# Two-hop relation-aware graph attention over edges sorted by head node

A Trainium2 kernel in raw Bass, and a series of changes to it. Each change is traced through the code, then its result is given.

The first part sorts the edges by head node: the Vector engine (DVE) compares head bits into one-hots, the PE counts and ranks 404 groups of eight columns with matmuls, and Pool scatters the records by DMA to their sorted places. Two hops then walk 26 chunks of 16 groups. Pool gathers the tail rows, the PE picks out head terms through a one-hot matmul, the DVE adds them and forms scores and scans a running maximum per head, and ACT takes the exponential. The weighted sums of a chunk follow one chunk later: the PE accumulates each half group into a window in banks[2] or banks[3], and the DVE adds that window into `acc`. Every engine runs its own program, and the order between engines comes from counting semaphores, many with thresholds computed from the group or chunk number.

## The inputs

The reference program's inputs, by name, type and shape:

~~~text
x: float32 [12500, 64]
src: int32 [412500]
dst: int32 [412500]
edge_type_50: int32 [412500]
edge_weight: float32 [412500]
L0_gnn_beta: float32 [1]
L0_gnn_eps: float32 [1]
L1_gnn_relation_emb: float32 [50, 64]
L1_gnn_fc_w: float32 [64, 128]
L1_gnn_fc_b: float32 [64]
~~~

## The kernel

This version passes the check below. Parts that the changes do not touch are left out, as marked.

~~~python
import numpy as np
import concourse.bass as bass
from concourse import mybir
from contextlib import ExitStack
F32 = mybir.dt.float32
BF16 = mybir.dt.bfloat16
I32 = mybir.dt.int32
ALU = mybir.AluOpType
ACT = mybir.ActivationFunctionType
AX = mybir.AxisListType
P = 128
NODES, D = 12500, 64
EDGES = 412500
RELS = 50
HEAD_TILES = -(-NODES // P)
LAST_NODES = NODES - (HEAD_TILES - 1) * P
PER_PART = -(-EDGES // P)
LAST_PART = EDGES - (P - 1) * PER_PART
GROUP = 8
PAIRS = GROUP // 2
HALF = GROUP // 2
TAB = 7
TAB_STEPS = HEAD_TILES // TAB
assert TAB * TAB_STEPS == HEAD_TILES and TAB_STEPS % 2 == 0
UNROLL = 2
DEPTH = 4
IN_GROUPS = -(-PER_PART // (GROUP * DEPTH)) * DEPTH
IN_TILES = IN_GROUPS * GROUP
BLOCKS = -(-(PER_PART + HEAD_TILES) // P)
TILES = BLOCKS * P
GROUPS = TILES // GROUP
POSITIONS = TILES * P
CHUNK_GROUPS = P // GROUP
CHUNKS = BLOCKS
HOP_STEPS = 28
HOP_ASKS = 6
TABLE = HEAD_TILES * P
ROW = 128
W0 = D + 2
WINDOW = HALF * W0
NEG = -1.5e38
LEAKY = 0.2
OUT_OF_BOUNDS = float(1 << 20)
def at_least(engine, sem, value):
    if isinstance(value, int) and value <= 0:
        return
    engine.wait_ge(sem, value)
def rounds(engine, count, body):
    body(0)
    with engine.Fori(1, count - 1) as i:
        body(i)
    body(count - 1)
def build(nc, x_d, src_d, dst_d, type_d, weight_d, beta_d, eps_d, rel_d, fcw_d, fcb_d, out_d):
    def dram(name, shape, dt=F32):
        return nc.dram_tensor(name, shape, dt, kind="Internal").ap()
# ... lines 56 to 63 left out
    with ctx:
        def sb(name, shape, dt=F32):
            return ctx.enter_context(nc.sbuf_tensor(name, shape, dt))
        def bank(name):
            return ctx.enter_context(nc.psum_tensor(name, [P, 512], F32))
        def sem(name):
            return ctx.enter_context(nc.semaphore(name))
# ... lines 71 to 99 left out
        A_TAIL, A_TYPE, A_HL, A_WT, A_EM, A_NS = (n * TILES for n in range(6))
        A_TJ = A_NS + TILES + 4
        A_ACC = A_TJ + TILES
        A_P = A_ACC + (HEAD_TILES + HALF - 1) * W0
        A_V = A_P + HEAD_TILES * RELS
        A_T = A_V + HEAD_TILES * D
        A_END = A_T + HEAD_TILES * D
        arena = sb("arena", [P, A_END])
        def part(at, size, dt=F32):
            v = arena[:, at:at + size]
            return v if dt == F32 else v.bitcast(dt)
# ... lines 111 to 128 left out
        S_REC = A_ACC
        S_STG = S_REC + 4 * IN_TILES
        S_LO = S_STG + IN_TILES
        S_HI = S_LO + IN_TILES // 2
# ... lines 133 to 174 left out
        back = [take(GROUP * D) for _ in range(DEPTH)]
        oh_t = [take(GROUP * P) for _ in range(2)]
        type_oh = [take(GROUP * RELS) for _ in range(2)]
        zed = take(GROUP * RELS)
        assert at <= A_END
        idx8_all = sb("idx8", [P, DEPTH * GROUP], I32)
        idx8 = [idx8_all[:, n * GROUP:(n + 1) * GROUP] for n in range(DEPTH)]
        reset2 = part(A_WT, TILES)
        after2 = part(A_EM, TILES)
        reset_min = sb("reset_min", [P, CHUNKS])
        after_min = sb("after_min", [P, CHUNKS])
        idx_c = sb("idx_c", [P, P], I32)
        hl_c = sb("hl_c", [P, P], BF16)
        hl_s = sb("hl_s", [P, P], BF16)
        type_c = sb("type_c", [P, P])
        e_c = sb("e_c", [P, P])
        wt_c = sb("wt_c", [P, P])
        leaky = sb("leaky", [P, P])
        scan_y = sb("scan_y", [P, P])
        scan_z = sb("scan_z", [P, P])
# ... lines 195 to 279 left out
        IN_ROUNDS = IN_GROUPS // UNROLL
        RANK_ROUNDS = IN_GROUPS // DEPTH
        GATHER_ROUNDS = GROUPS // DEPTH
        ROUNDS = GROUPS // UNROLL
# ... lines 284 to 294 left out
        factor_row = rows1[:, 4 * P + 8:5 * P + 8]
        def chunk_loop(engine, body, last):
            body(0)
            body(1)
            with engine.Fori(2, CHUNKS - 1) as c:
                body(c)
            for c in range(CHUNKS - 1, last):
                body(c)
        def is_chunk(c, *which):
            return isinstance(c, int) and c in which
        @block.sync
        def _(sp):
            sp.dma_start(params[:, 0:1], beta_d[:].unsqueeze(0).to_broadcast([P, 1])).then_inc(loaded, 16)
            sp.dma_start(params[:, 1:2], eps_d[:].unsqueeze(0).to_broadcast([P, 1])).then_inc(loaded, 16)
            sp.dma_start(fcw_sb[:], fcw_d).then_inc(loaded, 16)
            sp.dma_start(fcwb[:, D:D + 1], fcb_d[:].unsqueeze(1)).then_inc(loaded, 16)
            sp.dma_start(rel_sb[:], rel_d).then_inc(loaded, 16)
            for n, (col, view) in enumerate([(src_d, stage_i), (dst_d, stage_i), (type_d, stage_i), (weight_d, stage_f)]):
                sp.wait_ge(stage_free, n + 1)
                sp.dma_start(view[0:P - 1, 0:PER_PART],
                             col[0:(P - 1) * PER_PART].rearrange("(p j) -> p j", p=P - 1)).then_inc(stage_in, 16)
                sp.dma_start(view[P - 1:P, 0:LAST_PART],
                             col[(P - 1) * PER_PART:EDGES].unsqueeze(0)).then_inc(stage_in, 16)
            sp.wait_ge(blank_ready, 2)
            sp.dma_start(sorted_d.rearrange("(p j) f -> p (j f)", p=P), blank).then_inc(blank_done, 16)
            sp.wait_ge(tile_i_ready, 1)
            sp.dma_start(tile_of_d.rearrange("(r k) -> r k", k=BLOCKS), tile_i).then_inc(tile_saved, 16)
            sp.wait_ge(tile_saved, 16)
            sp.dma_start(tile_of, tile_of_d.unsqueeze(0)).then_inc(tile_loaded, 16)
            for k in range(DEPTH):
                sp.wait_ge(scattered[k], 16 * GROUP * RANK_ROUNDS)
# ... lines 326 to 328 left out
            for n in range(2):
                sp.dma_start(flags_d[n].rearrange("(r c) -> r c", r=P), same[:, n:n + TILES]).then_inc(flags_out, 16)
            def load_nodes(view3, table, n_ready, whole=True):
                sp.wait_ge(node_ready, n_ready)
                if whole:
# ... lines 334 to 350 left out
            for p in (1, 2):
# ... lines 352 to 355 left out
                def hop_chunk(c):
                    for g in range(CHUNK_GROUPS):
                        ahead, kb = (g + 2) // CHUNK_GROUPS, (g + 2) % DEPTH
                        if not (is_chunk(c, 0) and not ahead) and not (is_chunk(c, CHUNKS) and ahead):
                            grp = CHUNK_GROUPS * (c - 1) + g + 2
                            times = CHUNK_GROUPS // DEPTH * (c - 1 + ahead) + (g + 2) % CHUNK_GROUPS // DEPTH
                            sp.wait_ge(kept[p][kb], 16 * (times + 1))
                            sp.sem_inc(moves_begun, 1)
                            at_least(sp, scaled[p], grp - DEPTH + 1)
                            sp.sem_inc(moves_begun, 1)
                            sp.dma_start(back[kb], rows_d[bass.ds(grp * P, P), :]).then_inc(back_in[p][kb], 16)
                        if not is_chunk(c, CHUNKS):
                            grp, k = CHUNK_GROUPS * c + g, g % DEPTH
                            sp.wait_ge(gathered[p][k], 16 * GROUP * (CHUNK_GROUPS // DEPTH * c + g // DEPTH + 1))
                            sp.sem_inc(moves_begun, 1)
                            sp.dma_start(rows_d[bass.ds(grp * P, P), :].rearrange("p (s d) -> p s d", d=D),
                                         rows[k].rearrange("p (s r) -> p s r", r=ROW)[:, :, 0:D]).then_inc(kept[p][k], 16)
# ... lines 373 to 384 left out
        def _(pool):
            g = g_ = nc.gpsimd
            steps = [0]
            def link(ins):
                steps[0] += 1
                ins.then_inc(pool_step, 1)
                pool.wait_ge(pool_step, steps[0])
            def diagonal(out, base):
                link(g.memset(out[:], 0.0))
                link(g.affine_select(out=out[:], in_=out[:], compare_op=ALU.not_equal, fill=1.0, base=base,
                                     pattern=[[-1, P]], channel_multiplier=1))
# ... lines 396 to 412 left out
            def scatter_round(i):
                for k in range(DEPTH):
                    pool.wait_ge(dest_ready, DEPTH * i + k + 1)
                    pool.sem_inc(lot_begun, 1)
                    for s in range(GROUP):
# ... lines 418 to 437 left out
                def hop_chunk(c):
                    for g in range(CHUNK_GROUPS):
                        grp, k = CHUNK_GROUPS * c + g, g % DEPTH
                        if g % (CHUNK_GROUPS // 2) == 0:
                            pool.wait_ge(idx_ready[p], 2 * c + g // (CHUNK_GROUPS // 2) + 1)
                        at_least(pool, score_done[p], grp - DEPTH + 1)
                        at_least(pool, kept[p][k], 16 * (CHUNK_GROUPS // DEPTH * c + g // DEPTH))
                        pool.sem_inc(lot_begun, 1)
                        for s in range(GROUP):
                            g_.indirect_dma_start(
                                out=rows[k][:, s * ROW:(s + 1) * ROW], out_offset=None, in_=hop_d,
                                in_offset=bass.IndirectOffsetOnAxis(ap=idx_c[:, g * GROUP + s:g * GROUP + s + 1], axis=0),
                            ).then_inc(gathered[p][k], 16)
                chunk_loop(pool, hop_chunk, CHUNKS)
        def flip_from(n, k):
            src, dst, linear = flips[n]
            return src.rearrange("p (r k) -> p k r", k=BLOCKS)[:, k, :] if linear else src[:, k * P:(k + 1) * P]
# ... lines 455 to 460 left out
        FLIP_STEPS = len(flip_lots)
# ... lines 462 to 482 left out
            def flip(n):
                for m, (k, count) in enumerate(flip_lots):
                    act.wait_ge(flip_mm, FLIP_STEPS * n + m + 1)
                    a.copy(flip_to(n, k, count),
                           flip_banks[m % 2][:, 0:count * P].rearrange("p (k r) -> p k r", k=count)).then_inc(flipped, 1)
# ... lines 488 to 525 left out
                def hop_chunk(c):
                    if not is_chunk(c, 0):
                        for g in range(CHUNK_GROUPS):
                            grp, k, b = CHUNK_GROUPS * (c - 1) + g, g % DEPTH, g % 2
                            act.wait_ge(back_in[p][k], 16 * (CHUNK_GROUPS // DEPTH * (c - 1) + g // DEPTH + 1))
                            act.wait_ge(rhs_ready[p], grp + 1)
                            for s in range(GROUP):
                                ins = a.activation(rhs[b][:, s * W0:s * W0 + D], back[k][:, s * D:(s + 1) * D],
                                                   ACT.Copy, scale=rhs[b][:, s * W0 + D:s * W0 + D + 1])
                            ins.then_inc(scaled[p], 1)
                    if not is_chunk(c, CHUNKS):
                        act.wait_ge(exp_ask[p], c + 1)
                        a.activation(expo[:], expo[:], ACT.Exp).then_inc(exp_done[p], 1)
# ... lines 539 to 541 left out
        def _(dve):
# ... lines 543 to 549 left out
            def link(ins):
                steps[0] += 1
                ins.then_inc(dve_step, 1)
                dve.wait_ge(dve_step, steps[0])
            def ask():
                asked[0] += 1
                dve.sem_inc(to_pe, 1)
                dve.wait_ge(from_pe, asked[0])
# ... lines 558 to 561 left out
            def flip():
                flips_asked[0] += 1
                dve.sem_inc(flip_ready, 1)
                dve.wait_ge(flipped, FLIP_STEPS * flips_asked[0])
            def node_step():
                dve.sem_inc(node_ready, 1)
# ... lines 568 to 573 left out
            for n in range(4):
# ... lines 575 to 579 left out
                dve.wait_ge(stage_in, 32 * (n + 1))
                link(v.tensor_copy(rec[:, :, n], stage_f if n == 3 else stage_i))
                if n == 0:
                    link(v.tensor_single_scalar(half_i, stage_i, 127, ALU.bitwise_and))
                    link(v.tensor_copy(lo_bf, half_i))
                    link(v.tensor_single_scalar(half_i, stage_i, 7, ALU.arith_shift_right))
                    link(v.tensor_copy(hi_bf, half_i))
            link(v.memset(blank, 0.0))
            link(v.memset(blank.rearrange("p (j f) -> p j f", f=4)[:, :, 0], -1.0))
# ... lines 589 to 592 left out
            link(v.tensor_copy(fcwa[:, 0:D], fcw_sb[:, 0:D]))
            ask()
            link(v.tensor_copy(relT[:], banks[7][0:D, 0:RELS]))
            ask()
            link(v.tensor_copy(ab[:], banks[7][0:D + 1, 0:2 * RELS]))
            dve.wait_ge(blank_done, 16)
            def one_hots(b, first):
                lo = v.tensor_tensor(oh_lo[b].rearrange("p (s c) -> p s c", s=GROUP),
                                     iota_bf[:].unsqueeze(1).to_broadcast([P, GROUP, P]),
                                     lo_bf[:, bass.ds(first, GROUP)].unsqueeze(2).to_broadcast([P, GROUP, P]),
                                     ALU.is_equal)
                hi = v.tensor_tensor(oh_hi[b].rearrange("p (s c) -> p s c", s=GROUP),
                                     iota_bf[:, 0:HEAD_TILES].unsqueeze(1).to_broadcast([P, GROUP, HEAD_TILES]),
                                     hi_bf[:, bass.ds(first, GROUP)].unsqueeze(2).to_broadcast([P, GROUP, HEAD_TILES]),
                                     ALU.is_equal)
                return lo, hi
            def hist_round(i):
                for b in range(2):
                    grp = 2 * i + b
                    at_least(dve, hist_mm, grp - 1)
                    lo, hi = one_hots(b, grp * GROUP)
                    hi.then_inc(hist_oh, 1)
            rounds(dve, IN_ROUNDS, hist_round)
            dve.wait_ge(hist_mm, IN_GROUPS + 1)
            link(v.tensor_copy(hist, banks[6][:, 0:HEAD_TILES]))
            ask()
            link(v.tensor_scalar(tiles_i, banks[7][:, 0:HEAD_TILES], 127.0, None, ALU.add))
            link(v.tensor_single_scalar(tiles_i, tiles_i, 7, ALU.arith_shift_right))
# ... lines 621 to 630 left out
            dve.sem_inc(to_pe, 1)
            def prepare_rank(i, k):
                grp, b = DEPTH * i + k, k % 2
                at_least(dve, scattered[k], 16 * GROUP * i)
                v.tensor_copy(rec8[k].rearrange("p (s f) -> p s f", f=4),
                              rec[:, bass.ds(grp * GROUP, GROUP), :]).then_inc(rec_ready, 1)
                at_least(dve, queried, PAIRS * (grp - 1))
                lo, hi = one_hots(b, grp * GROUP)
                hi.then_inc(oh_ready, 1)
            def rank(grp, k):
                b = k % 2
                dve.wait_ge(rec_ready, grp + 1)
                dve.wait_ge(oh_ready, grp + 1)
                at_least(dve, rank_step, 3 * grp)
                for h in range(2):
                    dve.wait_ge(hb_ready, 2 * grp + h + 1)
                    at_least(dve, rank_read, 2 * grp)
                    for s in range(4 * h, 4 * h + 4):
                        width = P * (1 + s % 2)
                        ins = v.scalar_tensor_tensor(
                            junk[s][:, 0:width], banks[1 + h][:, (s % 4 + 1) * P - width:(s % 4 + 1) * P],
                            rec8[k][:, 4 * s:4 * s + 1], earlier2[:, 2 * P - width:2 * P],
                            ALU.is_equal, ALU.mult, accum_out=occ8[b][:, s:s + 1])
                    ins.then_inc(heads_read, 1)
                for h in range(2):
                    dve.wait_ge(queried, PAIRS * grp + 2 * h + 2)
                    for s in range(4 * h, 4 * h + 4):
                        ins = v.tensor_tensor_reduce(
                            out=junk2[s],
                            in0=banks[4 + h][:, (s % 4) * HEAD_TILES:(s % 4 + 1) * HEAD_TILES],
                            in1=oh_hi[b][:, s * HEAD_TILES:(s + 1) * HEAD_TILES], scale=1.0, scalar=0.0,
                            op0=ALU.mult, op1=ALU.add, accum_out=base8[b][:, s:s + 1])
                    ins.then_inc(rank_read, 1)
                dve.wait_ge(rank_read, 2 * grp + 2)
                v.tensor_tensor(pos8[b], occ8[b], base8[b], ALU.add).then_inc(rank_step, 1)
                dve.wait_ge(rank_step, 3 * grp + 1)
                v.tensor_single_scalar(pos_lo, pos8[b], 127, ALU.bitwise_and)
                v.tensor_single_scalar(pos_hi, pos8[b], 7, ALU.arith_shift_right)
                v.tensor_scalar(pad8, rec8[k].rearrange("p (s f) -> p s f", f=4)[:, :, 0], 0.0, OUT_OF_BOUNDS,
                                ALU.is_lt, ALU.mult).then_inc(rank_step, 1)
                dve.wait_ge(rank_step, 3 * grp + 2)
                v.scalar_tensor_tensor(dest_f, pos_lo, float(TILES), pos_hi, ALU.mult, ALU.add).then_inc(rank_step, 1)
                dve.wait_ge(rank_step, 3 * grp + 3)
                v.tensor_tensor(dest8[k], dest_f, pad8, ALU.add).then_inc(dest_ready, 1)
            def rank_round(i):
                for k in range(DEPTH):
                    prepare_rank(i, k)
                    if not (isinstance(i, int) and i == k == 0):
                        rank(DEPTH * i + k - 1, (k - 1) % DEPTH)
            rounds(dve, RANK_ROUNDS, rank_round)
            rank(IN_GROUPS - 1, DEPTH - 1)
            dve.wait_ge(dest_ready, IN_GROUPS)
            for k in range(DEPTH):
                dve.wait_ge(scattered[k], 16 * GROUP * RANK_ROUNDS)
            dve.sem_inc(sort_read, 1)
            dve.wait_ge(srec_in, 16)
            dve.wait_ge(tile_loaded, 16)
            link(v.tensor_copy(em, srec[:, :, 0]))
# ... lines 689 to 694 left out
            link(v.tensor_scalar(scan_a, em, 0.0, -1000.0, ALU.is_lt, ALU.mult))
            link(v.tensor_tensor(local_head, same_i, scan_a, ALU.add))
            flip()
            link(v.tensor_copy(edge_col, scan_a[:, TILES - 1:TILES]))
            ask()
            link(v.tensor_copy(edge_in, banks[7][:, 0:1]))
            link(v.tensor_tensor(same[:, 1:TILES], scan_a[:, 1:TILES], scan_a[:, 0:TILES - 1], ALU.is_equal))
            link(v.tensor_tensor(same[:, 0:1], scan_a[:, 0:1], edge_in, ALU.is_equal))
            link(v.memset(same[0:1, 0:1], 0.0))
# ... lines 704 to 767 left out
            def only_last(out, in_):
                link(v.tensor_tensor(out, in_, after, ALU.mult))
                link(v.tensor_tensor(out, in_, out, ALU.subtract))
# ... lines 771 to 794 left out
            def sums(p):
                link(v.memset(acc, 0.0))
                dve.sem_inc(sum_begin[p], 1)
                def indices(i, k):
                    at_least(dve, gathered[0][k], 16 * GROUP * i)
                    v.tensor_copy(idx8[k], tail_i[:, bass.ds((DEPTH * i + k) * GROUP, GROUP)]).then_inc(idx_ready[0], 1)
                def prepare(grp, b):
                    at_least(dve, summed[p], 2 * grp - 2)
# ... lines 803 to 806 left out
                    v.tensor_tensor(oh[b].rearrange("p (s c) -> p s c", s=GROUP),
                                    iota_row[:].unsqueeze(1).to_broadcast([P, GROUP, P]),
                                    local_head[:, bass.ds(grp * GROUP, GROUP)].unsqueeze(2).to_broadcast([P, GROUP, P]),
                                    ALU.is_equal).then_inc(rhs_ready[p], 1)
                def add(grp, b):
                    width = W0 if p == 0 else W0 - 1
# ... lines 813 to 856 left out
            def scan_chunk(p, c):
                done = [0]
                answers = [0]
                def clink(ins):
                    done[0] += 1
                    ins.then_inc(scan_step[p], 1)
                    dve.wait_ge(scan_step[p], HOP_STEPS * c + done[0])
                def ask_pe():
                    answers[0] += 1
                    dve.sem_inc(scan_ask[p], 1)
                    dve.wait_ge(scan_ans[p], HOP_ASKS * c + answers[0])
                reset = reset2[:, bass.ds(c * P, P)]
                dve.wait_ge(score_done[p], CHUNK_GROUPS * (c + 1))
                v.tensor_copy(after_c[:], after2[:, bass.ds(c * P, P)])
                ask_pe()
                clink(v.tensor_scalar(scan_v[:], banks[6][:, 0:P], LEAKY, None, ALU.mult))
                clink(v.tensor_tensor(leaky[:], scan_v[:], banks[6][:, 0:P], ALU.max))
                clink(v.tensor_tensor_scan(out=scan_y[:], data0=reset, data1=leaky[:], initial=NEG,
                                           op0=ALU.add, op1=ALU.max))
                clink(v.tensor_copy(carry_col, scan_y[:, P - 1:P]))
                clink(v.tensor_copy(reset_col, reset_min[:, bass.ds(c, 1)]))
                ask_pe()
                clink(v.tensor_copy(rows1[:, 0:2 * P], banks[7][0:1, 0:2 * P]))
                clink(v.tensor_copy(carried_row[:, 0:1], carried_row[:, P:P + 1]))
                clink(v.tensor_tensor_scan(out=carried_row[:, 1:P + 1], data0=reset_row, data1=max_row,
                                           initial=carried_row[:, 0:1], op0=ALU.add, op1=ALU.max))
                ask_pe()
                clink(v.tensor_copy(carry_in, banks[7][:, 2 * P:2 * P + 1]))
                clink(v.tensor_tensor_scan(out=scan_y[:], data0=reset, data1=leaky[:], initial=carry_in,
                                           op0=ALU.add, op1=ALU.max))
                clink(v.tensor_tensor(scan_v[:], scan_y[:], after_c[:], ALU.mult))
                clink(v.tensor_tensor(scan_v[:], scan_y[:], scan_v[:], ALU.subtract))
                clink(v.tensor_tensor_scan(out=scan_z[:, ::-1], data0=after_c[:, ::-1], data1=scan_v[:, ::-1],
                                           initial=0.0, op0=ALU.mult, op1=ALU.add))
                clink(v.tensor_copy(carry_col, scan_z[:, 0:1]))
                clink(v.tensor_copy(reset_col, after_min[:, bass.ds(c, 1)]))
                ask_pe()
                clink(v.tensor_copy(rows1[:, 0:2 * P], banks[7][0:1, 0:2 * P]))
                clink(v.tensor_tensor_scan(out=back_row[:, 0:P][:, ::-1], data0=reset_row[:, ::-1],
                                           data1=max_row[:, ::-1], initial=0.0, op0=ALU.mult, op1=ALU.add))
                ask_pe()
                clink(v.tensor_copy(carry_in, banks[7][:, 2 * P:2 * P + 1]))
                clink(v.tensor_tensor_scan(out=scan_z[:, ::-1], data0=after_c[:, ::-1], data1=scan_v[:, ::-1],
                                           initial=carry_in, op0=ALU.mult, op1=ALU.add))
                clink(v.tensor_tensor(expo[:, 0:P], leaky[:], scan_z[:], ALU.subtract))
                last = expo[0:1, P:P + 1]
                clink(v.memset(expo[:, P:P + 1], 0.0))
                clink(v.tensor_tensor(last, carried_row[:, 0:1], scan_z[0:1, 0:1], ALU.subtract))
                clink(v.scalar_tensor_tensor(last, reset2[0:1, bass.ds(c * P, 1)], 0.0, last, ALU.is_equal, ALU.mult))
                dve.sem_inc(exp_ask[p], 1)
                dve.wait_ge(exp_done[p], c + 1)
                clink(v.tensor_scalar(last, last, 1.0, None, ALU.subtract))
                clink(v.tensor_scalar(factor_row, iota_row[0:1, :], local_head[0:1, bass.ds(c * P, 1)], last, ALU.is_equal, ALU.mult))
                clink(v.tensor_scalar(factor_row, factor_row, 1.0, None, ALU.add))
                ask_pe()
                clink(v.tensor_copy(wt_c[:], banks[6][:, P:2 * P]))
                clink(v.tensor_copy(rescale[:], banks[7][:, 2 * P + 1:2 * P + 2]))
                assert (done[0], answers[0]) == (HOP_STEPS, HOP_ASKS), (done, answers)
            def hop(p):
# ... lines 916 to 919 left out
                def indices(c, n):
                    v.tensor_copy(idx_c[:, n * half:(n + 1) * half],
                                  tail_i[:, bass.ds(c * P + n * half, half)]).then_inc(idx_ready[p], 1)
                def prepare_score(c, g):
                    grp, b = CHUNK_GROUPS * c + g, g % 2
                    at_least(dve, p_done[p], grp - 1)
                    dve.wait_ge(hlb_ready[p], grp + 1)
                    v.tensor_scalar(oh_t[b], banks[4 + b][:].bitcast(BF16), iota_col[:], None,
                                    ALU.is_equal).then_inc(oht_ready[p], 1)
                    v.tensor_tensor(type_oh[b].rearrange("p (s c) -> p s c", s=GROUP),
                                    iota_row[:, 0:RELS].unsqueeze(1).to_broadcast([P, GROUP, RELS]),
                                    type_c[:, g * GROUP:(g + 1) * GROUP].unsqueeze(2).to_broadcast([P, GROUP, RELS]),
                                    ALU.is_equal).then_inc(toh_ready[p], 1)
                def prepare_sum(c, g):
                    grp, b = CHUNK_GROUPS * (c - 1) + g, g % 2
                    at_least(dve, summed[p], 2 * grp - 2)
                    v.tensor_copy(rhs[b].rearrange("p (s c) -> p s c", c=W0)[:, :, D], wt_c[:, g * GROUP:(g + 1) * GROUP])
                    v.tensor_tensor(oh[b].rearrange("p (s c) -> p s c", s=GROUP),
                                    iota_row[:].unsqueeze(1).to_broadcast([P, GROUP, P]),
                                    hl_s[:, g * GROUP:(g + 1) * GROUP].unsqueeze(2).to_broadcast([P, GROUP, P]),
                                    ALU.is_equal).then_inc(rhs_ready[p], 1)
                def score_ops(c, g):
                    grp, b, k = CHUNK_GROUPS * c + g, g % 2, g % DEPTH
                    z3 = zed.rearrange("p (s c) -> p s c", s=GROUP)
                    dve.wait_ge(gathered[p][k], 16 * GROUP * (CHUNK_GROUPS // DEPTH * c + g // DEPTH + 1))
                    dve.wait_ge(p_done[p], grp + 1)
                    at_least(dve, score_done[p], grp)
                    v.tensor_tensor(z3, banks[b][:, 0:GROUP * RELS].rearrange("p (s c) -> p s c", s=GROUP),
                                    rows[k].rearrange("p (s r) -> p s r", r=ROW)[:, :, D:D + RELS],
                                    ALU.add).then_inc(z_step[p], 1)
                    yield
                    dve.wait_ge(toh_ready[p], grp + 1)
                    dve.wait_ge(z_step[p], 2 * grp + 1)
                    v.tensor_tensor(zed, zed, type_oh[b], ALU.mult).then_inc(z_step[p], 1)
                    yield
                    dve.wait_ge(z_step[p], 2 * grp + 2)
                    v.tensor_reduce(e_c[:, g * GROUP:(g + 1) * GROUP], z3, AX.X, ALU.add).then_inc(score_done[p], 1)
                    yield
                def add_ops(c, g):
                    grp = CHUNK_GROUPS * (c - 1) + g
                    _, tiles = nc.values_load_multi_w_load_instructions(
                        tile_of[:, bass.ds(grp * GROUP, GROUP)], engines=[mybir.EngineType.DVE], min_val=0,
                        max_val=HEAD_TILES - 1, skip_runtime_bounds_check_because="clamped when made")
                    if g == 0:
                        at_least(dve, added[p], 2 * CHUNK_GROUPS * (c - 1))
                        to = acc[:, bass.ds(tiles[0] * W0, D + 1)]
                        v.tensor_scalar(to, to, rescale[:], None, ALU.mult).then_inc(rescaled[p], 1)
                        dve.wait_ge(rescaled[p], c)
                    for h in range(2):
                        dve.wait_ge(summed[p], 2 * grp + h + 1)
                        at_least(dve, added[p], 2 * grp + h)
                        to = acc[:, bass.ds(tiles[HALF * h] * W0, WINDOW)]
                        v.tensor_tensor(to, to, banks[2 + h][:, 0:WINDOW], ALU.add).then_inc(added[p], 1)
                        yield
                def work(c, g):
                    scores = score_ops(c, g - 1) if not is_chunk(c, CHUNKS) and g else iter(())
                    adds = add_ops(c, g - 2) if not is_chunk(c, 0) and g > 1 else iter(())
                    next(scores, None)
                    if not is_chunk(c, 0) and g < CHUNK_GROUPS:
                        prepare_sum(c, g)
                    next(scores, None)
                    next(adds, None)
                    next(scores, None)
                    next(adds, None)
                def hop_chunk(c):
                    scoring = not is_chunk(c, CHUNKS)
                    if not is_chunk(c, 0):
                        v.tensor_copy(hl_s[:], hl_c[:]).then_inc(chunk_step[p], 1)
                        dve.wait_ge(chunk_step[p], c)
                    if scoring:
                        v.tensor_copy(hl_c[:], local_head[:, bass.ds(c * P, P)])
                        v.tensor_copy(type_c[:], types[:, bass.ds(c * P, P)]).then_inc(hl_ready[p], 1)
                        dve.wait_ge(hl_ready[p], c + 1)
                    for g in range(CHUNK_GROUPS):
                        if g == CHUNK_GROUPS // 2 + 1 and not is_chunk(c, CHUNKS - 1, CHUNKS):
                            indices(c + 1, 0)
                        if scoring:
                            prepare_score(c, g)
                        work(c, g)
                    work(c, CHUNK_GROUPS)
                    if not is_chunk(c, CHUNKS - 1, CHUNKS):
                        indices(c + 1, 1)
                    if scoring:
                        scan_chunk(p, c)
                    if not is_chunk(c, 0):
                        for _ in add_ops(c, CHUNK_GROUPS - 1):
                            pass
                indices(0, 0)
                indices(0, 1)
                chunk_loop(dve, hop_chunk, CHUNKS + 1)
                dve.wait_ge(added[p], 2 * GROUPS)
            dve.wait_ge(flags_in, 32)
            link(v.tensor_scalar(reset2, reset2, 1.0, -NEG, ALU.subtract, ALU.mult))
            link(v.tensor_scalar(not_last[:], iota_col[:], float(P - 1), None, ALU.is_lt))
            ends = after2.rearrange("r (c p) -> r c p", p=P)[:, :, P - 1]
            link(v.tensor_scalar(ends, ends, not_last[:], None, ALU.mult))
# ... lines 1016 to 1047 left out
        def _(pe):
            t = nc.tensor
            asked = [0]
            def run(lot):
# ... lines 1052 to 1056 left out
                (t.transpose(out, lhs, r) if kind == "T"
                 else t.matmul(out, lhs, r, start=True, stop=True)).then_inc(from_pe, 1)
            def carry(back):
                run([("T", banks[7][0:1, 0:P], carry_col, identity[:]),
# ... lines 1061 to 1068 left out
            def hist_round(i):
                for b in range(2):
                    pe.wait_ge(hist_oh, 2 * i + b + 1)
                    for s in range(GROUP):
                        ins = t.matmul(count, oh_lo[b][:, s * P:(s + 1) * P],
                                       oh_hi[b][:, s * HEAD_TILES:(s + 1) * HEAD_TILES],
                                       start=False, stop=False, skip_group_check=True)
                    ins.then_inc(hist_mm, 1)
            rounds(pe, IN_ROUNDS, hist_round)
            t.matmul(count, zeros_bf[:], zeros_bf[:, 0:HEAD_TILES], start=False, stop=True,
                     skip_group_check=True).then_inc(hist_mm, 1)
            run([("M", banks[7][:, 0:HEAD_TILES], ones[:], hist),
                 ("M", banks[7][:, P:P + HEAD_TILES], lower_of[:], hist)])
            nxt = banks[0][:, 0:HEAD_TILES]
            asked[0] += 1
            pe.wait_ge(to_pe, asked[0])
            t.matmul(nxt, identity[:], start_pos, start=True, stop=False, skip_group_check=True).then_inc(updated, 1)
            def heads_as_rows(grp, k, h):
                pe.wait_ge(rec_ready, grp + 1)
                at_least(pe, heads_read, 2 * grp + h - 1)
                for s in range(4 * h, 4 * h + 4):
                    ins = t.transpose(banks[1 + h][:, (s % 4) * P:(s % 4 + 1) * P],
                                      rec8[k][:, 4 * s:4 * s + 1].to_broadcast([P, P]), identity[:])
                ins.then_inc(hb_ready, 1)
            def lo_transposed(grp, b):
                pe.wait_ge(oh_ready, grp + 1)
                at_least(pe, lo_t_ready, grp - 1)
                for s in range(GROUP):
                    ins = t.transpose(banks[6 + b][:].bitcast(BF16)[:, s * P:(s + 1) * P],
                                      oh_lo[b][:, s * P:(s + 1) * P], identity_bf[:])
                ins.then_inc(ot_ready, 1)
            def rank_round(i):
                for k in range(DEPTH):
                    grp, b = DEPTH * i + k, k % 2
                    more = not (isinstance(grp, int) and grp == IN_GROUPS - 1)
                    for q in range(PAIRS):
                        n, h = grp * PAIRS + q, q // 2
                        pe.wait_ge(counts_ready, n + 1)
                        for s in (2 * q, 2 * q + 1):
                            ins = t.matmul(nxt, oh_lo[b][:, s * P:(s + 1) * P],
                                           oh_hi[b][:, s * HEAD_TILES:(s + 1) * HEAD_TILES],
                                           start=False, stop=False, skip_group_check=True)
                        ins.then_inc(updated, 1)
                        if q == 0:
                            pe.wait_ge(lo_t_ready, grp + 1)
                        if q % 2 == 0:
                            at_least(pe, rank_read, 2 * grp + h - 1)
                        for s in (2 * q, 2 * q + 1):
                            ins = t.matmul(banks[4 + h][:, (s % 4) * HEAD_TILES:(s % 4 + 1) * HEAD_TILES],
                                           lo_t[b][:, s * P:(s + 1) * P], counts[q % 2], start=True, stop=True)
                        ins.then_inc(queried, 1)
                        if more and q < 2:
                            heads_as_rows(grp + 1, (k + 1) % DEPTH, q)
                        if more and q == 2:
                            lo_transposed(grp + 1, (k + 1) % 2)
            heads_as_rows(0, 0, 0)
            heads_as_rows(0, 0, 1)
            lo_transposed(0, 0)
            rounds(pe, RANK_ROUNDS, rank_round)
            def flip(n):
                pe.wait_ge(flip_ready, n + 1)
                for m, (k, count) in enumerate(flip_lots):
                    at_least(pe, flipped, FLIP_STEPS * n + m - 1)
                    for c in range(count):
                        ins = t.transpose(flip_banks[m % 2][:, c * P:(c + 1) * P], flip_from(n, k + c), identity[:])
                    ins.then_inc(flip_mm, 1)
            flip(0)
# ... lines 1136 to 1138 left out
            carry(False)
            carry(True)
            carry(False)
            carry(True)
            flip(2)
            flip(3)
            def in_window(window, tile, first, n, width):
                if n == 0:
                    return window[:, 0:width]
                slot = nc.s_assert_within(tile - first, 0, n, skip_runtime_bounds_check_because=
                                          "every head tile has an edge tile, so the next is at most one further")
                return window[:, bass.ds(slot * W0, width)]
            def add_window(window, tiles, h, one_hot, right, width):
                first = tiles[HALF * h]
                t.matmul(window[:, 0:WINDOW], zeros_bf[:], zeros_wide[:, 0:WINDOW], start=True, stop=False,
# ... lines 1154 to 1160 left out
            def sums(p):
                width = W0 if p == 0 else W0 - 1
                def one(i):
                    for b in range(2):
# ... lines 1165 to 1171 left out
                        for h in range(2):
                            add_window(banks[2 * b + h], tiles, h, oh[b], rhs[b], width).then_inc(summed[p], 1)
                rounds(pe, ROUNDS, one)
            sums(0)
            for p in (1, 2):
                pe.wait_ge(tab_ready[p], 1)
                for n in range(TAB_STEPS):
# ... lines 1179 to 1181 left out
                    for m in range(TAB):
                        ins = t.transpose(banks[2 * b + m // 4][:, (m % 4) * P:(m % 4 + 1) * P], stg[b][:, m, :],
                                          identity[:])
                    ins.then_inc(tab_t[p], 1)
                    pe.wait_ge(tab_copied[p], n + 1)
                    at_least(pe, tab_staged[p], n - 1)
                    for m in range(TAB):
                        ins = t.matmul(banks[4 + 2 * b + m // 4][:, (m % 4) * 2 * RELS:(m % 4 + 1) * 2 * RELS],
                                       emb_t[b][:, m * P:(m + 1) * P], ab[:], start=True, stop=True)
                    ins.then_inc(tab_mm[p], 1)
                pe.wait_ge(tab_staged[p], TAB_STEPS)
                def heads_as_rows_again(c, g):
                    grp = CHUNK_GROUPS * c + g
                    at_least(pe, oht_ready[p], grp - 1)
                    for s in range(GROUP):
                        ins = t.transpose(banks[4 + g % 2][:].bitcast(BF16)[:, s * P:(s + 1) * P],
                                          hl_c[:, g * GROUP + s:g * GROUP + s + 1].to_broadcast([P, P]), identity_bf[:])
                    ins.then_inc(hlb_ready[p], 1)
                def head_terms(c, g):
                    grp, b = CHUNK_GROUPS * c + g, g % 2
                    _, tiles = nc.values_load_multi_w_load_instructions(
                        tile_of[:, bass.ds(grp * GROUP, GROUP)], engines=[mybir.EngineType.PE], min_val=0,
                        max_val=HEAD_TILES - 1, skip_runtime_bounds_check_because="clamped when made")
                    at_least(pe, z_step[p], 2 * grp - 3)
                    pe.wait_ge(oht_ready[p], grp + 1)
                    for s in range(GROUP):
                        ins = t.matmul(banks[b][:, s * RELS:(s + 1) * RELS], oh_t[b][:, s * P:(s + 1) * P],
                                       p_tab[:, bass.ds(tiles[s] * RELS, RELS)], start=True, stop=True)
                    ins.then_inc(p_done[p], 1)
                def weighted_sums(c, g):
                    grp, b = CHUNK_GROUPS * (c - 1) + g, g % 2
                    _, tiles = nc.values_load_multi_w_load_instructions(
                        tile_of[:, bass.ds(grp * GROUP, GROUP)], engines=[mybir.EngineType.PE], min_val=0,
                        max_val=HEAD_TILES - 1, skip_runtime_bounds_check_because="clamped when made")
                    pe.wait_ge(rhs_ready[p], grp + 1)
                    pe.wait_ge(scaled[p], grp + 1)
                    for h in range(2):
                        at_least(pe, added[p], 2 * grp + h - 1)
                        add_window(banks[2 + h], tiles, h, oh[b], rhs[b], D + 1).then_inc(summed[p], 1)
                def hop_chunk(c):
                    scoring, summing = not is_chunk(c, CHUNKS), not is_chunk(c, 0)
                    if scoring:
                        pe.wait_ge(hl_ready[p], c + 1)
# ... lines 1225 to 1254 left out
_INS = ['x', 'src', 'dst', 'edge_type_50', 'edge_weight', 'L0_gnn_beta', 'L0_gnn_eps', 'L1_gnn_relation_emb',
        'L1_gnn_fc_w', 'L1_gnn_fc_b']
def kernel(**inputs):
# ... lines 1258 to 1263 left out
    for name in _INS:
        a = _np.ascontiguousarray(inputs[name])
        arrays[f"in_{name}"] = a
        args.append(nc.dram_tensor(f"in_{name}", a.shape, _mybir.dt.from_np(a.dtype), kind="ExternalInput").ap())
    out = nc.dram_tensor("out_x", (NODES, D), _mybir.dt.float32, kind="ExternalOutput").ap()
# ... lines 1269 to 1272 left out
~~~

## The check

Each version is built for the chip and then run in the instruction-level simulator with its race detector on. The run must end, and the outputs must be finite and agree with the reference within bounds. A version can fail by a data race (a PSUM bank conflict among them), a semaphore race, a deadlock, NaN or inf, wrong values, a read of memory that it has not written, or a refusal by the build. The simulator fills memory that was never written with NaN and refuses most reads of bytes that still belong to an earlier tile.

## Change 1, to the kernel above

~~~diff
--- before.py
+++ after.py
@@ -596,22 +596,22 @@
             ask()
             link(v.tensor_copy(ab[:], banks[7][0:D + 1, 0:2 * RELS]))
             dve.wait_ge(blank_done, 16)
-            def one_hots(b, first):
-                lo = v.tensor_tensor(oh_lo[b].rearrange("p (s c) -> p s c", s=GROUP),
-                                     iota_bf[:].unsqueeze(1).to_broadcast([P, GROUP, P]),
-                                     lo_bf[:, bass.ds(first, GROUP)].unsqueeze(2).to_broadcast([P, GROUP, P]),
-                                     ALU.is_equal)
-                hi = v.tensor_tensor(oh_hi[b].rearrange("p (s c) -> p s c", s=GROUP),
-                                     iota_bf[:, 0:HEAD_TILES].unsqueeze(1).to_broadcast([P, GROUP, HEAD_TILES]),
-                                     hi_bf[:, bass.ds(first, GROUP)].unsqueeze(2).to_broadcast([P, GROUP, HEAD_TILES]),
-                                     ALU.is_equal)
-                return lo, hi
+            def one_hot_lo(b, first):
+                return v.tensor_tensor(oh_lo[b].rearrange("p (s c) -> p s c", s=GROUP),
+                                       iota_bf[:].unsqueeze(1).to_broadcast([P, GROUP, P]),
+                                       lo_bf[:, bass.ds(first, GROUP)].unsqueeze(2).to_broadcast([P, GROUP, P]),
+                                       ALU.is_equal)
+            def one_hot_hi(b, first):
+                return v.tensor_tensor(oh_hi[b].rearrange("p (s c) -> p s c", s=GROUP),
+                                       iota_bf[:, 0:HEAD_TILES].unsqueeze(1).to_broadcast([P, GROUP, HEAD_TILES]),
+                                       hi_bf[:, bass.ds(first, GROUP)].unsqueeze(2).to_broadcast([P, GROUP, HEAD_TILES]),
+                                       ALU.is_equal)
             def hist_round(i):
                 for b in range(2):
                     grp = 2 * i + b
                     at_least(dve, hist_mm, grp - 1)
-                    lo, hi = one_hots(b, grp * GROUP)
-                    hi.then_inc(hist_oh, 1)
+                    one_hot_lo(b, grp * GROUP)
+                    one_hot_hi(b, grp * GROUP).then_inc(hist_oh, 1)
             rounds(dve, IN_ROUNDS, hist_round)
             dve.wait_ge(hist_mm, IN_GROUPS + 1)
             link(v.tensor_copy(hist, banks[6][:, 0:HEAD_TILES]))
@@ -634,9 +634,12 @@
                 at_least(dve, scattered[k], 16 * GROUP * i)
                 v.tensor_copy(rec8[k].rearrange("p (s f) -> p s f", f=4),
                               rec[:, bass.ds(grp * GROUP, GROUP), :]).then_inc(rec_ready, 1)
+                yield
                 at_least(dve, queried, PAIRS * (grp - 1))
-                lo, hi = one_hots(b, grp * GROUP)
-                hi.then_inc(oh_ready, 1)
+                one_hot_lo(b, grp * GROUP)
+                yield
+                one_hot_hi(b, grp * GROUP).then_inc(oh_ready, 1)
+                yield
             def rank(grp, k):
                 b = k % 2
                 dve.wait_ge(rec_ready, grp + 1)
@@ -663,22 +666,37 @@
                     ins.then_inc(rank_read, 1)
                 dve.wait_ge(rank_read, 2 * grp + 2)
                 v.tensor_tensor(pos8[b], occ8[b], base8[b], ALU.add).then_inc(rank_step, 1)
+            def destinations(grp, k):
+                b = k % 2
                 dve.wait_ge(rank_step, 3 * grp + 1)
+                at_least(dve, dest_ready, grp)
                 v.tensor_single_scalar(pos_lo, pos8[b], 127, ALU.bitwise_and)
                 v.tensor_single_scalar(pos_hi, pos8[b], 7, ALU.arith_shift_right)
                 v.tensor_scalar(pad8, rec8[k].rearrange("p (s f) -> p s f", f=4)[:, :, 0], 0.0, OUT_OF_BOUNDS,
                                 ALU.is_lt, ALU.mult).then_inc(rank_step, 1)
+                yield
                 dve.wait_ge(rank_step, 3 * grp + 2)
                 v.scalar_tensor_tensor(dest_f, pos_lo, float(TILES), pos_hi, ALU.mult, ALU.add).then_inc(rank_step, 1)
+                yield
                 dve.wait_ge(rank_step, 3 * grp + 3)
                 v.tensor_tensor(dest8[k], dest_f, pad8, ALU.add).then_inc(dest_ready, 1)
+                yield
             def rank_round(i):
                 for k in range(DEPTH):
-                    prepare_rank(i, k)
-                    if not (isinstance(i, int) and i == k == 0):
-                        rank(DEPTH * i + k - 1, (k - 1) % DEPTH)
+                    grp = DEPTH * i + k
+                    preparing = prepare_rank(i, k)
+                    placing = iter(()) if isinstance(grp, int) and grp < 2 else destinations(grp - 2, (k - 2) % DEPTH)
+                    for _ in range(3):
+                        next(preparing)
+                        next(placing, None)
+                    if not (isinstance(grp, int) and grp == 0):
+                        rank(grp - 1, (k - 1) % DEPTH)
             rounds(dve, RANK_ROUNDS, rank_round)
+            for _ in destinations(IN_GROUPS - 2, DEPTH - 2):
+                pass
             rank(IN_GROUPS - 1, DEPTH - 1)
+            for _ in destinations(IN_GROUPS - 1, DEPTH - 1):
+                pass
             dve.wait_ge(dest_ready, IN_GROUPS)
             for k in range(DEPTH):
                 dve.wait_ge(scattered[k], 16 * GROUP * RANK_ROUNDS)
@@ -1117,12 +1135,10 @@
                             ins = t.matmul(banks[4 + h][:, (s % 4) * HEAD_TILES:(s % 4 + 1) * HEAD_TILES],
                                            lo_t[b][:, s * P:(s + 1) * P], counts[q % 2], start=True, stop=True)
                         ins.then_inc(queried, 1)
-                        if more and q < 2:
-                            heads_as_rows(grp + 1, (k + 1) % DEPTH, q)
+                        if q < 2:
+                            heads_as_rows(grp, k, q)
                         if more and q == 2:
                             lo_transposed(grp + 1, (k + 1) % 2)
-            heads_as_rows(0, 0, 0)
-            heads_as_rows(0, 0, 1)
             lo_transposed(0, 0)
             rounds(pe, RANK_ROUNDS, rank_round)
             def flip(n):
~~~

The change splits the one-hot builder in two, makes prepare_rank and a new destinations generators that rank_round interleaves, places groups two behind, and moves heads_as_rows into its own group's PE pass. Two things are to be checked: whether the rank_step and dest_ready thresholds match the new issue order through the tail, and whether the PE and DVE waits on hb_ready, heads_read and queried form no cycle.

`rank(g)` now ends with the `pos8[b]` add, which raises rank_step to 3g+1; `destinations(g)` raises it to 3g+2 and 3g+3, then dest_ready to g+1. Iteration grp issues prepare_rank(grp) interleaved with destinations(grp - 2), then rank(grp - 1). The sequence is therefore rank(0), destinations(0), rank(1), and rank(1) finds its 3. Both generators have three yields, so `for _ in range(3)` empties them. The tail issues destinations(402), rank(403), destinations(403), and dest_ready reaches IN_GROUPS = 404. prepare_rank(grp) needs the scatter of group grp-4, whose dest_ready was issued in iteration grp-2.

In PE pass g, `heads_as_rows(grp, k, q)` waits for rec_ready g+1 and heads_read 2g+q-1. lo_transposed(g) already awaited oh_ready g+1, issued behind that rec8 copy. The wait for rank_read 2g-1 at q = 0 names an increment that rank(g-1) issues behind both its heads_read increments.

At q = 2 the pass needs oh_ready g+2 from prepare_rank(g+1). The DVE issues that, interleaved with destinations(g-1), before rank(g). Apart from the scatter of group g-3 it asks only for queried 4g, complete with pass g-1. No wait printed in pass g names an increment of rank(g), so these waits form no cycle.

Verdict: it passes the check.

Result: the version passed the check.

## Change 2, to the kernel above

~~~diff
--- before.py
+++ after.py
@@ -1001,9 +1001,6 @@
                         indices(c + 1, 1)
                     if scoring:
                         scan_chunk(p, c)
-                    if not is_chunk(c, 0):
-                        for _ in add_ops(c, CHUNK_GROUPS - 1):
-                            pass
                 indices(0, 0)
                 indices(0, 1)
                 chunk_loop(dve, hop_chunk, CHUNKS + 1)
~~~

The change removes the loop over add_ops(c, CHUNK_GROUPS - 1) that followed scan_chunk at the end of the Vector engine's hop_chunk. Two things are to be checked: whether the calls of work add every group of a chunk into acc so that added[p] reaches 2 * GROUPS, and whether the waits on added[p] in weighted_sums can all be met across chunk boundaries.

`work(c, g)` runs `add_ops(c, g - 2)` for g above 1, and hop_chunk calls it with g = 0 to 16. That covers groups 0 to 14 of a chunk; group 15 belonged to the deleted loop. Each add_ops raises added[p] by 2, so hop_chunk(1) ends at 30 where the group numbers count 32. Group 15's windows never enter `acc`, and 26 chunks give 780 against the closing wait for 2 * GROUPS = 832.

In `weighted_sums`, group 15 asks for added 29 and 30, so the PE completes it and summed stands at 32. weighted_sums(2, 0) is grp 16, and its half 0 waits for `2 * grp + h - 1` = 31, with 30 there.

On the DVE, prepare_sum(2, 0) and prepare_sum(2, 1) ask for summed 30 and 32. In work(2, 2), prepare_sum(2, 2) stands before the first step of add_ops(2, 0) and asks for 34. Only group 16 on the PE can raise summed past 32, and the PE waits for an add that the DVE has behind this wait. The two engines hold each other, long before the closing wait.

Verdict: it deadlocks.

Result: the version deadlocked.

~~~text
DeadlockException: Deadlock detected!
simulate(): machine quiescent with 21 timeline(s) still parked — deadlock:
  core 0 I-11366: parked on SemWait { wait: SyncWait { sync_type: semaphore, id: 213, ant_name: Some("summed1"), wait_mode: sem_ge_reg, wait_value: None, wait_reg: Some("DVE_tmp_11363") }, receive_overhead_ns: 7 }
  core 0 I-11367: parked on DeviceAcquire { device: Engine { engine: DVE, component: WAIT_STAGE }, role: OTHER, parts: DeviceParts { mask: 65535, mode: 0 } }
  core 0 I-25071: parked on DeviceAcquire { device: Engine { engine: PE, component: WAIT_STAGE }, role: OTHER, parts: DeviceParts { mask: 65535, mode: 0 } }
  core 0 I-25071: parked on SemWait { wait: SyncWait { sync_type: semaphore, id: 216, ant_name: Some("added1"), wait_mode: sem_ge_reg, wait_value: None, wait_reg: Some("PE_tmp_25068") }, receive_overhead_ns: 29 }
[cut]
~~~

## Change 3, to the kernel above

~~~diff
--- before.py
+++ after.py
@@ -1117,12 +1117,10 @@
                             ins = t.matmul(banks[4 + h][:, (s % 4) * HEAD_TILES:(s % 4 + 1) * HEAD_TILES],
                                            lo_t[b][:, s * P:(s + 1) * P], counts[q % 2], start=True, stop=True)
                         ins.then_inc(queried, 1)
-                        if more and q < 2:
-                            heads_as_rows(grp + 1, (k + 1) % DEPTH, q)
+                        if q < 2:
+                            heads_as_rows(grp, k, q)
                         if more and q == 2:
                             lo_transposed(grp + 1, (k + 1) % 2)
-            heads_as_rows(0, 0, 0)
-            heads_as_rows(0, 0, 1)
             lo_transposed(0, 0)
             rounds(pe, RANK_ROUNDS, rank_round)
             def flip(n):
~~~

The change makes the PE issue heads_as_rows for the current group inside that group's pass, instead of one group ahead, and drops the two calls before the loop. Two things are to be checked: whether rank's waits on hb_ready and the PE's waits on heads_read and rank_read form no cycle, and whether rec8[k] still holds group grp when the transposes read it.

In PE pass g, `heads_as_rows(grp, k, q)` waits for rec_ready g+1 and heads_read 2g+q-1, after the queries of pair q. The pass has already waited, at q = 0, for rank_read 2g-1. rank(g-1) issues that increment after both its heads_read increments, 2g-1 and 2g, and the DVE queue is strict FIFO, as the Trainium skill's PSUM page states. So the transposes wait for nothing of rank(g). At q = 2, oh_ready g+2 comes from prepare_rank(g+1), which the DVE issues before rank(g) and which needs, apart from the scatter of group g-3, only queried 4g from earlier passes. rank(g) waits for hb_ready 2g+1 and 2g+2, raised at q = 0 and q = 1 of pass g. The condition `q < 2` covers every pass, so rank(403) finds 808 = 2 * 404.

rec8[k] is filled by prepare_rank(g), and the transposes read it behind rec_ready g+1. Its next writer is prepare_rank(g+4), four iterations later. The DVE must first pass rank(g), in iteration g+1, whose wait for hb_ready 2g+2 means that all eight transposes are complete. The buffer still holds group g when read.

Verdict: it passes the check.

Result: the version passed the check.
